# Start-up of the kernel rearranged: input loads and their semaphores split, tensor-engine idle products added, small-parameter work on the Vector engine spread over the first batch loop, zero row moved

A Trainium2 kernel in raw Bass, reviewed for correctness before it was run.

## The reference

~~~python
import numpy as np
import jax
import jax.numpy as jnp
def _softmax(x, axis=-1):
    return jax.nn.softmax(x, axis=axis)
def _gelu(x):
    return jax.nn.gelu(x, approximate=True)
def _silu(x):
    return jax.nn.silu(x)
def _sigmoid(x):
    return jax.nn.sigmoid(x)
def _layernorm(x, axis=-1, eps=1e-05):
    m = jnp.mean(x, axis=axis, keepdims=True)
    v = jnp.var(x, axis=axis, keepdims=True)
    return (x - m) / jnp.sqrt(v + eps)
def _scatter_add(tgt, idx, src, axis=0):
    return tgt.at[idx].add(src)
def _segment_sum(src, seg, n):
    return jax.ops.segment_sum(src, seg, n)
kernel_name = 'mk_metaformer_d1_conv_nchw1024_r4_504821'
def setup_inputs(seed: int=0):
    np.random.seed(seed)
    _w = jnp.asarray
    def _rec_inputs():
        import jax
        import jax.numpy as jnp
        _gk = jax.random.key(seed)
        x = -0.000125 + 0.9999 * jax.random.normal(jax.random.fold_in(_gk, 1), (8, 256, 16, 16), jnp.float32)
        return x
    x = _rec_inputs()
    def _L0_conv_setup():
        import jax, jax.numpy as jnp
        import numpy as np
        from jax import lax
        GROUPS = 32
        EPS = 1e-05
        def _bilinear_resize(img, oh, ow):
            H, W = (img.shape[-2], img.shape[-1])
            def idx(n_in, n_out):
                x = (jnp.arange(n_out, dtype=jnp.float32) + 0.5) * (n_in / n_out) - 0.5
                x = jnp.clip(x, 0.0, n_in - 1)
                i0 = jnp.floor(x).astype(jnp.int32)
                i1 = jnp.minimum(i0 + 1, n_in - 1)
                return (i0, i1, x - i0)
            r0, r1, tr = idx(H, oh)
            c0, c1, tc = idx(W, ow)
            top = img[..., r0, :]
            bot = img[..., r1, :]
            row = top + (bot - top) * tr[:, None]
            left = row[..., c0]
            right = row[..., c1]
            return left + (right - left) * tc
        key = jax.random.key(seed)
        ks = jax.random.split(key, 12)
        b, c, h, w = (8, 256, 16, 16)
        cg = c // GROUPS
        s = 1.0 / np.sqrt(cg)
        inp = {'x': jax.random.normal(ks[0], (b, c, h, w), jnp.float32), 'w1': jax.random.normal(ks[1], (cg, cg), jnp.float32) * s, 'b1': jax.random.normal(ks[2], (cg,), jnp.float32) * 0.01, 'gn_gamma': jnp.ones((cg,), jnp.float32), 'gn_beta': jnp.zeros((cg,), jnp.float32), 'w_dw': jax.random.normal(ks[3], (cg, 1, 3, 3), jnp.float32) * (1.0 / 3.0), 'b_dw': jax.random.normal(ks[4], (cg,), jnp.float32) * 0.01, 'w_pw': jax.random.normal(ks[5], (cg, cg), jnp.float32) * s, 'b_pw': jax.random.normal(ks[6], (cg,), jnp.float32) * 0.01, 'w_fp': jax.random.normal(ks[7], (cg, cg), jnp.float32) * s, 'b_fp': jax.random.normal(ks[8], (cg,), jnp.float32) * 0.01}
        return inp
    _L0_conv_all = _L0_conv_setup()
    _L0_conv_in = {k: v for k, v in _L0_conv_all.items() if k in ('w1', 'b1', 'gn_gamma', 'gn_beta', 'w_dw', 'b_dw', 'w_pw', 'b_pw', 'w_fp', 'b_fp')}
    del _L0_conv_all
    def _L0_ffn_setup():
        import jax, jax.numpy as jnp
        import numpy as np
        TOP_K = 2
        key = jax.random.key(seed)
        ks = jax.random.split(key, 6)
        B, L, D, E, F = (2, 512, 256, 8, 1024)
        x = jax.random.normal(ks[0], (B, L, D), dtype=jnp.float32)
        Wg = jax.random.normal(ks[1], (D, E), dtype=jnp.float32) * D ** (-0.5)
        W1 = jax.random.normal(ks[2], (E, D, F), dtype=jnp.float32) * D ** (-0.5)
        b1 = jnp.zeros((E, F), dtype=jnp.float32)
        W2 = jax.random.normal(ks[3], (E, F, D), dtype=jnp.float32) * F ** (-0.5)
        b2 = jnp.zeros((E, D), dtype=jnp.float32)
        return {'x': x, 'Wg': Wg, 'W1': W1, 'b1': b1, 'W2': W2, 'b2': b2}
    _L0_ffn_all = _L0_ffn_setup()
    _L0_ffn_in = {k: v for k, v in _L0_ffn_all.items() if k in ('Wg', 'W1', 'b1', 'W2', 'b2')}
    del _L0_ffn_all
    return {'x': x, 'L0_conv_w1': _L0_conv_in['w1'], 'L0_conv_b1': _L0_conv_in['b1'], 'L0_conv_gn_gamma': _L0_conv_in['gn_gamma'], 'L0_conv_gn_beta': _L0_conv_in['gn_beta'], 'L0_conv_w_dw': _L0_conv_in['w_dw'], 'L0_conv_b_dw': _L0_conv_in['b_dw'], 'L0_conv_w_pw': _L0_conv_in['w_pw'], 'L0_conv_b_pw': _L0_conv_in['b_pw'], 'L0_conv_w_fp': _L0_conv_in['w_fp'], 'L0_conv_b_fp': _L0_conv_in['b_fp'], 'L0_ffn_Wg': _L0_ffn_in['Wg'], 'L0_ffn_W1': _L0_ffn_in['W1'], 'L0_ffn_b1': _L0_ffn_in['b1'], 'L0_ffn_W2': _L0_ffn_in['W2'], 'L0_ffn_b2': _L0_ffn_in['b2']}
def reference(x, L0_conv_w1, L0_conv_b1, L0_conv_gn_gamma, L0_conv_gn_beta, L0_conv_w_dw, L0_conv_b_dw, L0_conv_w_pw, L0_conv_b_pw, L0_conv_w_fp, L0_conv_b_fp, L0_ffn_Wg, L0_ffn_W1, L0_ffn_b1, L0_ffn_W2, L0_ffn_b2):
    import jax
    import jax.numpy as jnp
    def _L0_conv_ref(x, w1, b1, gn_gamma, gn_beta, w_dw, b_dw, w_pw, b_pw, w_fp, b_fp):
        import jax, jax.numpy as jnp
        import numpy as np
        from jax import lax
        GROUPS = 32
        EPS = 1e-05
        def _bilinear_resize(img, oh, ow):
            H, W = (img.shape[-2], img.shape[-1])
            def idx(n_in, n_out):
                x = (jnp.arange(n_out, dtype=jnp.float32) + 0.5) * (n_in / n_out) - 0.5
                x = jnp.clip(x, 0.0, n_in - 1)
                i0 = jnp.floor(x).astype(jnp.int32)
                i1 = jnp.minimum(i0 + 1, n_in - 1)
                return (i0, i1, x - i0)
            r0, r1, tr = idx(H, oh)
            c0, c1, tc = idx(W, ow)
            top = img[..., r0, :]
            bot = img[..., r1, :]
            row = top + (bot - top) * tr[:, None]
            left = row[..., c0]
            right = row[..., c1]
            return left + (right - left) * tc
        b, c, h, w = x.shape
        cg = c // GROUPS
        bg = b * GROUPS
        gx = x.reshape(bg, cg, h, w)
        x_h = gx.mean(axis=3, keepdims=True)
        x_w = gx.mean(axis=2, keepdims=True)
        cat = jnp.concatenate([x_h, jnp.transpose(x_w, (0, 1, 3, 2))], axis=2)
        hw = jnp.einsum('oc,bcln->boln', w1, cat) + b1[None, :, None, None]
        xh_g, xw_g = (hw[:, :, :h], hw[:, :, h:])
        gated = gx * jax.nn.sigmoid(xh_g) * jax.nn.sigmoid(jnp.transpose(xw_g, (0, 1, 3, 2)))
        mu = gated.mean(axis=(-2, -1), keepdims=True)
        var = gated.var(axis=(-2, -1), keepdims=True)
        x1 = (gated - mu) / jnp.sqrt(var + EPS) * gn_gamma[None, :, None, None] + gn_beta[None, :, None, None]
        dw = lax.conv_general_dilated(gx, w_dw, window_strides=(1, 1), padding=((1, 1), (1, 1)), feature_group_count=cg, dimension_numbers=('NCHW', 'OIHW', 'NCHW'))
        dw = dw + b_dw[None, :, None, None]
        x2 = jnp.einsum('oc,bchw->bohw', w_pw, dw) + b_pw[None, :, None, None]
        freq_mag = jnp.abs(jnp.fft.rfft2(gx, norm='ortho'))
        fm = freq_mag.mean(axis=-1)
        fmap = _bilinear_resize(fm, h, w)
        freq_feat = fmap[:, None] * w_fp.sum(axis=1)[None, :, None, None] + b_fp[None, :, None, None]
        s1 = jax.nn.softmax(x1.mean(axis=(-2, -1)), axis=-1)
        s2 = jax.nn.softmax(x2.mean(axis=(-2, -1)), axis=-1)
        wts = jnp.einsum('bc,bchw->bhw', s1, x2) + jnp.einsum('bc,bchw->bhw', s2, x1)
        weights = wts[:, None] + freq_feat
        return (gx * jax.nn.sigmoid(weights)).reshape(b, c, h, w)
    def _L0_ffn_ref(x, Wg, W1, b1, W2, b2):
        import jax, jax.numpy as jnp
        import numpy as np
        TOP_K = 2
        b, l, d = x.shape
        E = Wg.shape[1]
        xt = x.reshape(b * l, d)
        N = xt.shape[0]
        S = jax.nn.sigmoid(xt @ Wg)
        G, I = jax.lax.top_k(S, TOP_K)
        h = jax.nn.gelu(jnp.einsum('nd,edf->enf', xt, W1) + b1[:, None, :])
        y = jnp.einsum('enf,efd->end', h, W2) + b2[:, None, :]
        combine = jnp.zeros((N, E), dtype=x.dtype).at[jnp.arange(N)[:, None], I].add(G)
        out = jnp.einsum('ne,end->nd', combine, y)
        return out.reshape(b, l, d)
    def _gn(v, G=32, eps=1e-05):
        B_, C_, H_, W_ = v.shape
        g = v.reshape(B_, G, C_ // G, H_, W_)
        m = jnp.mean(g, axis=(2, 3, 4), keepdims=True)
        s = jnp.var(g, axis=(2, 3, 4), keepdims=True)
        return ((g - m) / jnp.sqrt(s + eps)).reshape(v.shape)
    def _ln_c(v, eps=1e-06):
        m = jnp.mean(v, axis=1, keepdims=True)
        s = jnp.var(v, axis=1, keepdims=True)
        return (v - m) / jnp.sqrt(s + eps)
    def _ln_t(v, eps=1e-05):
        m = jnp.mean(v, axis=-1, keepdims=True)
        s = jnp.var(v, axis=-1, keepdims=True)
        return (v - m) / jnp.sqrt(s + eps)
    def _to_tokens(v):
        B_, C_, H_, W_ = v.shape
        return v.reshape(B_, C_, H_ * W_).transpose(0, 2, 1)
    def _from_tokens(t, like):
        B_, C_, H_, W_ = like.shape
        return t.transpose(0, 2, 1).reshape(B_, C_, H_, W_)
    x = x + _L0_conv_ref(_ln_c(x), L0_conv_w1, L0_conv_b1, L0_conv_gn_gamma, L0_conv_gn_beta, L0_conv_w_dw, L0_conv_b_dw, L0_conv_w_pw, L0_conv_b_pw, L0_conv_w_fp, L0_conv_b_fp)
    t = _to_tokens(x)
    t = t + _L0_ffn_ref(_ln_t(t), L0_ffn_Wg, L0_ffn_W1, L0_ffn_b1, L0_ffn_W2, L0_ffn_b2)
    x = _from_tokens(t, x)
    return x
_drawn_inputs = setup_inputs
def setup_inputs(seed=0):
    import zlib
    import numpy as np
    out = dict(_drawn_inputs(seed))
    spreads = {'L0_conv_gn_gamma': (1.0, 0.2),
     'L0_conv_gn_beta': (0.0, 0.1),
     'L0_ffn_b1': (0.0, 0.1),
     'L0_ffn_b2': (0.0, 0.1)}
    factors = {'L0_conv_b1': 155.131, 'L0_conv_b_dw': 6.02, 'L0_conv_b_pw': 12.567, 'L0_conv_b_fp': 2.799}
    for name, (base, spread) in spreads.items():
        noise = np.random.default_rng([zlib.crc32(name.encode()), seed]).standard_normal(out[name].shape)
        drawn = base * np.exp(spread * noise) if base else spread * noise
        out[name] = jnp.asarray(drawn.astype(out[name].dtype))
    for name, factor in factors.items():
        out[name] = (out[name] * factor).astype(out[name].dtype)
    return out
~~~

## The kernel before

This version passed the check below.

Parts that the change does not touch are left out, as marked.

~~~python
from contextlib import ExitStack
import numpy as np
import concourse.bass as bass
from concourse import mybir
ALU = mybir.AluOpType
ACT = mybir.ActivationFunctionType
AX_X = mybir.AxisListType.X
F32 = mybir.dt.float32
F16 = mybir.dt.float16
I32 = mybir.dt.int32
U32 = mybir.dt.uint32
U8 = mybir.dt.uint8
P = 128
B, C, H, W = 8, 256, 16, 16
PX = H * W
NTOK = B * PX
NBLK = NTOK // P
CG = 8
HALVES = C // P
NT = B * HALVES
PAD = H + 2
KW = W // 2 + 1
NF = H * KW
NMIX = 2 * NF + H + W
TAPS = 3
E, F, TOP_K = 8, 1024, 2
DC, FC = C // P, F // P
SLOTS_MOST = NTOK * TOP_K
TILES = SLOTS_MOST // P + E - 1
TCOL = TILES + 1
TROWS = NTOK + P
EPS_C, EPS_G = 1e-6, 1e-5
XS, WS, HS, GS = 64.0, 256.0, 16.0, 16384.0
LOW = -3e38
PIECE = DC * F
EXPERT = 4 * PIECE
EARLY = 4
FULL = SLOTS_MOST // P - (E - 1)
FIRST = [-(-FULL * p // E) for p in range(E)]
MADE_FIRST = -(-SLOTS_MOST // P // E)
ROWS = [P] * (SLOTS_MOST // P) + [P * (E - m) // E for m in range(1, E)]
QUARTERS = 4
NQ = E * QUARTERS
QF = F * DC // 2
NSTG = 4
QUARTERS_FIRST = QUARTERS
UNROLL = 4
LEAD = 3
NBIAS = 4
SCALES_BEHIND = 5
MULTIPLES = 1.5 * P * 2 ** 23
EARLY_GATES = 10
GATES_AT_ONCE = 3
DVE_GATES = 13
POOL_PADS = 6
TINY = 1e-30
def _columns(widths):
    at, out = 0, {}
    for name, n in widths:
        out[name] = slice(at, at + n)
        at += n
    return out, at
CONST, NCONST = _columns([("ident", P), ("blocks", P), ("resize", H), ("own", CG),
                          ("tiles", TCOL), ("before", E * E), ("steps", NBLK), ("token", NBLK), ("rev", E),
                          ("spare", 1), ("minusrow", 1), ("spread", P), ("dft", DC * NMIX)])
C16, NC16 = _columns([("ident", P), ("earlier", P), ("ones", P), ("bias", P), ("iota", P), ("tiles", TCOL)])
PAR, NPAR = _columns([("w1", CG), ("wpw", CG), ("wdw", 9), ("b1", 1), ("gamma", 1), ("beta", 1),
                      ("bdw", 1), ("bpw", 1), ("bfp", 1), ("betarow", CG), ("wfp", CG * CG),
                      ("bpwrow", P), ("wg", HALVES * E), ("b1e", E * FC)])
def build(nc, x_tok, const, const16, params, w1, w2, b2, out):
    with ExitStack() as ctx:
        def sb(name, shape, dt=F32):
            return ctx.enter_context(nc.sbuf_tensor(name, shape, dt))
        def sem(name):
            return ctx.enter_context(nc.semaphore(name))
        xn_rows = nc.dram_tensor("xn_rows", [TROWS, C], F32, kind="Internal").ap()
# ... lines 77 to 79 left out
        stg = late[:, 2 * (E - EARLY) * PIECE:].rearrange("p (s n) -> p s n", n=QF)
        xln_tok = late[:, 0:NBLK * C].rearrange("p (k c) -> p k c", c=C)
        o = NBLK * C
        xln_pad = late[:, o:o + NT * PAD * PAD].rearrange("p (t h w) -> p t h w", h=PAD, w=PAD)
        o += NT * PAD * PAD
        gated = late[:, o:o + NT * PX].rearrange("p (t n) -> p t n", n=PX)
        z = gated
        o += NT * PX
        mag = late[:, o:o + NT * NF].rearrange("p (t n) -> p t n", n=NF)
        zrow = late[:, o:o + C]
        o += NT * NF
        sg = late[:, o:o + NT * (H + W)].rearrange("p (t n) -> p t n", n=H + W)
        o += NT * (H + W)
        xt = sb("xt", [P, NBLK, C])
        fb = sb("fb", [P, 6144])
        cst = sb("cst", [P, NCONST])
        c16 = sb("c16", [P, NC16], F16)
        par = sb("par", [P, NPAR])
        b2t = sb("b2t", [P, NBIAS, C])
        b1t = sb("b1t", [P, NBIAS, FC])
# ... lines 100 to 179 left out
        found = sb("found", [P, TCOL])
        ps = ctx.enter_context(nc.psum_tensor("ps", [P, 8, 512], F32))
        WB = [0, 1]
        TAP_ORDER, TAP_BANK, BACK = [0, 1, 2, 3, 4, 6, 5, 7], [6, 7, 6, 7, 6, 7, 2, 7], [3, 5]
        xT_ps = ps[:, 0, 0:256]
        def h_ps(s):
            return ps[:, 1 + 2 * s:3 + 2 * s, :].rearrange("p b n -> p (b n)")
        def y_ps(s):
            return ps[:, 5 + s, :]
        const_in = sem("const_in")
        x_in = [sem(f"x_in{i}") for i in range(4)]
        stg_in = [sem(f"stg_in{i}") for i in range(NSTG)]
        bias_in = [sem(f"bias_in{i}") for i in range(NBIAS)]
        perm_done = sem("perm_done")
        spare_set = sem("spare_set")
        t_out = sem("t_out")
        xn_out = sem("xn_out")
        hi_done = sem("hi_done")
        x_logit_mm = sem("x_logit_mm")
        xlg_read = sem("xlg_read")
# ... lines 200 to 279 left out
        out_rows = out[0:NTOK, :].rearrange("(k p) c -> p k c", p=P)
        xn_dram = xn_rows[0:NTOK, :].rearrange("(k p) c -> p k c", p=P)
        x_dram = x_tok.rearrange("(k p) c -> p k c", p=P)
        col = lambda name, k=0: par[:, PAR[name].start + k:PAR[name].start + k + 1]
        cc = lambda name: cst[:, CONST[name]]
        inner = lambda t0, n: xln_pad[:, t0:t0 + n, 1:1 + H, 1:1 + W]
        block = ctx.enter_context(nc.Block())
        @block.sync
        def _(sp):
            sp.dma_start(x_t := xt[:, 0:4, :], x_dram[:, 0:4, :]).then_inc(x_in[0], 16)
            sp.dma_start(par[:, :], params).then_inc(const_in, 16)
            sp.dma_start(cst[:, :], const).then_inc(const_in, 16)
            sp.dma_start(c16[:, :], const16).then_inc(const_in, 16)
            for q in range(1, 4):
                sp.dma_start(xt[:, 4 * q:4 * q + 4, :], x_dram[:, 4 * q:4 * q + 4, :]).then_inc(x_in[q], 16)
            sp.wait_ge(spare_zero, 1)
            sp.dma_start(xn_rows[NTOK:TROWS, :], zrow).then_inc(spare_set, 16)
            sp.dma_start(out[NTOK:TROWS, :], zrow).then_inc(spare_set, 16)
            place, expert = sp.alloc_register("place"), sp.alloc_register("expert")
            def load(h):
                if h % QUARTERS == 0:
                    sp.reg_load(expert, perm[0:1, h // QUARTERS:h // QUARTERS + 1].bitcast(I32))
                e = sp.snap(expert, min_val=0, max_val=E - 1)
                if h >= NSTG:
# ... lines 304 to 331 left out
            for b in range(B):
                sp.wait_ge(t_done, b + 1)
                sp.dma_start(out_rows[:, 2 * b:2 * b + 2, :], xt[:, 2 * b:2 * b + 2, :]).then_inc(t_out, 16)
                if b == B - 2:
                    for early in range(B - 1):
# ... lines 337 to 352 left out
            sp.wait_ge(add_out, 16 * TILES)
        @block.gpsimd
        def _(pool):
            nc.gpsimd.memset(late[:, NBLK * C:NBLK * C + NT * PAD * PAD], 0.0).then_inc(pad_zero, 1)
            nc.gpsimd.memset(zrow, 0.0).then_inc(spare_zero, 1)
            nc.gpsimd.memset(minus_half[:, :], -0.5)
            nc.gpsimd.memset(fb[:, 1824:2848], 0.0)
            nc.gpsimd.memset(fb[:, 0:1024], 0.0).then_inc(pad_zero, 1)
            g = nc.gpsimd
            pool.wait_ge(const_in, 48)
            g.tensor_copy(turner[:, :, 0:P], cc("ident").unsqueeze(1).broadcast_to([P, HALVES, P])).then_inc(turner_set, 1)
            pool.wait_ge(pad_zero, 2)
            def scales(b):
                at = slice(2 * b, 2 * b + 2)
                pool.wait_ge(var_t, b + 1)
                g.tensor_scalar(shift64[:, at], tmv[:, at, 0], -1.0, None, ALU.mult)
                g.tensor_scalar(trs64[:, at], tmv[:, at, 1], EPS_G, 1.0 / XS ** 2, ALU.add, ALU.mult).then_inc(pool_step, 1)
                pool.wait_ge(pool_step, 2 * b + 1)
                g.tensor_tensor(out=trs64[:, at], in0=trs64[:, at], in1=minus_half[:, at], op=ALU.pow)\
                    .then_inc(pool_step, 1)
                pool.wait_ge(pool_step, 2 * b + 2)
                g.tensor_tensor(out=shift64[:, at], in0=shift64[:, at], in1=trs64[:, at], op=ALU.mult).then_inc(trs_done, 1)
            for b in range(POOL_PADS):
                pool.wait_ge(tr_copied, b + 1)
                g.tensor_copy(inner(2 * b, 2), xc[:, b % 2, :].rearrange("p (t h w) -> p t h w", t=2, w=W))\
                    .then_inc(padded, 1)
            for t in range(NT):
                pool.wait_ge(gate_sig, 1 if t < EARLY_GATES else 2)
                if t == 0:
                    pool.wait_ge(padded, POOL_PADS)
                if t == 2 * POOL_PADS:
                    pool.wait_ge(tr_copied, B)
                g.tensor_tensor(
                    out=gated[:, t].rearrange("p (h w) -> p h w", w=W), in0=xln_pad[:, t, 1:1 + H, 1:1 + W],
                    in1=sg[:, t, 0:H].unsqueeze(2).broadcast_to([P, H, W]), op=ALU.mult).then_inc(gate_row, 1)
            for t in range(DVE_GATES, NT):
                pool.wait_ge(gate_row, t + 1)
                gv = gated[:, t].rearrange("p (h w) -> p h w", w=W)
                g.tensor_tensor(out=gv, in0=gv, in1=sg[:, t, H:H + W].unsqueeze(1).broadcast_to([P, H, W]),
                                op=ALU.mult).then_inc(gate_col, 1)
            for u in range(NT // 2):
                if u % 2 == 0:
                    pool.wait_ge(fm_done, u // 2 + 1)
                if u >= 2:
                    pool.wait_ge(map_done, u - 1)
                for s in range(2):
                    t = 2 * u + s
# ... lines 400 to 405 left out
            for b in range(B - SCALES_BEHIND, B):
                scales(b)
            pool.wait_ge(table_done, 1)
            pool.wait_ge(spare_set, 32)
            pool.wait_ge(t_out, 16 * B)
            pool.wait_ge(xn_out, 16 * B)
            def gather(i):
                g = i % UNROLL
                if i >= UNROLL:
                    pool.wait_ge(xT_mm, i - (UNROLL - 1))
                nc.gpsimd.indirect_dma_start(
                    out=xg[0:ROWS[i], g, :], out_offset=None, in_=xn_rows,
                    in_offset=bass.IndirectOffsetOnAxis(ap=idx[0:ROWS[i], i:i + 1].bitcast(U32), axis=0),
                ).then_inc(g_in[g], 16)
            def add(i):
                if i > 0:
                    pool.wait_ge(add_out, 16 * i)
                pool.wait_ge(y_done, i + 1)
                nc.gpsimd.indirect_dma_start(
                    out=out, out_offset=bass.IndirectOffsetOnAxis(ap=idx[0:ROWS[i], i:i + 1].bitcast(U32), axis=0),
# ... lines 426 to 433 left out
        @block.scalar
        def _(act):
            def split_hi(h):
                act.wait_ge(stg_in[h % NSTG], 16 * (h // NSTG + 1))
                nc.scalar.activation(quarter(h, 0), staged(h), ACT.Copy, scale=WS).then_inc(hi_done, 1)
            def deviation(dst, var, eps, done):
                nc.scalar.activation(dst, var, ACT.Sqrt, bias=eps[:, 0:1]).then_inc(done, 1)
            def gate_sigmoids(g, tiles):
                act.wait_ge(gate_mm, g + 1)
                lines = ps[:, 4, tiles.start * (H + W):tiles.stop * (H + W)].rearrange("p (t n) -> p t n", n=H + W)
                nc.scalar.activation(sg[:, tiles, :], lines, ACT.Sigmoid, bias=col("b1"), scale=1.0 / H)\
                    .then_inc(gate_sig, 1)
            act.wait_ge(eps_set, 1)
            for b in range(2):
                act.wait_ge(var_c, b + 1)
                deviation(dev[:, 2 * b:2 * b + 2], mv[:, 2 * b:2 * b + 2, 1], eps_c, dev_c)
            act.wait_ge(exp_in, 1)
            nc.scalar.activation(prow[:, 2 * CG:3 * CG], prow[:, CG:2 * CG], ACT.Exp).then_inc(exp_done, 1)
            for b in range(B):
                if b + 2 < B:
                    act.wait_ge(var_c, b + 3)
                    deviation(dev[:, 2 * b + 4:2 * b + 6], mv[:, 2 * b + 4:2 * b + 6, 1], eps_c, dev_c)
                act.wait_ge(tr_done, b + 1)
                if b >= 2:
                    act.wait_ge(padded, b - 1)
                if b >= POOL_PADS:
                    nc.scalar.activation(inner(2 * b, 2), ps[:, b % 2, :].rearrange("p (t h w) -> p t h w", t=2, w=W),
                                         ACT.Copy)
                nc.scalar.activation(xc[:, b % 2, :], ps[:, b % 2, :], ACT.Copy).then_inc(tr_copied, 1)
                for t in (2 * b, 2 * b + 1):
                    act.wait_ge(dft_done, t + 1)
                    if t >= 2:
                        act.wait_ge(mag_done, t - 1)
                    nc.scalar.activation(rc[:, t, :], ps[:, 2 + t % 2, 2 * NF:NMIX], ACT.Copy)
                    nc.scalar.activation(sq[:, t % 2, :], ps[:, 2 + t % 2, 0:2 * NF], ACT.Square).then_inc(sq_done, 1)
                if b == EARLY_GATES // 2:
                    gate_sigmoids(0, slice(0, EARLY_GATES))
            def shift(u):
                act.wait_ge(taps_mm, TAP_ORDER.index(u) + 1)
                if u >= 4:
                    act.wait_ge(map_done, u - 3 if u < 6 else u - 1)
                for r in range(TAPS):
                    q = slice(32 * r, 32 * r + 32)
# ... lines 477 to 483 left out
            shift(0)
            act.wait_ge(exp_in, 2)
            nc.scalar.activation(s2r[:, 1, :], s2r[:, 0, :], ACT.Exp).then_inc(exp_done, 1)
            shift(1)
            shift(2)
            act.wait_ge(mag_done, NT)
            nc.scalar.activation(mag, mag, ACT.Sqrt).then_inc(root_done, 1)
            shift(3)
            act.wait_ge(var_g, 1)
            deviation(grs[:, :], gmv[:, :, 1], eps_g, dev_g)
            nc.scalar.activation(warm[:, :], eps_c, ACT.Sigmoid)
            def sigmoids(u):
                act.wait_ge(map_done, u + 1)
                for t in (2 * u, 2 * u + 1):
                    if t == 0:
                        act.wait_ge(coef_done, 5)
                    if t >= 2:
                        act.wait_ge(z_done, t - 1)
                    nc.scalar.activation(sig[:, t % 2, :], ps[:, WB[u % 2], (t % 2) * PX:(t % 2 + 1) * PX],
                                         ACT.Sigmoid, bias=bias[:, t:t + 1]).then_inc(sig_done, 1)
            def rows(b):
                act.wait_ge(trs_done, b + 1)
                for k in (2 * b, 2 * b + 1):
                    nc.scalar.activation(xn[:, k, :], xt[:, k, :], ACT.Identity, bias=shift64[:, k:k + 1],
                                         scale=trs64[:, k:k + 1]).then_inc(xn_done, 1)
            def turned_hi(n):
                act.wait_ge(xT_mm, n + 1)
                if n >= 2:
                    act.wait_ge(l1_mm, n - 1)
                nc.scalar.activation(cut(xT[:, n % 2, 0:C], n), cut(xT_ps, n), ACT.Copy).then_inc(xThi_done, 1)
            for u in range(B):
# ... lines 515 to 521 left out
            for h in range(QUARTERS_FIRST):
                split_hi(h)
            act.wait_ge(logit_done, 2)
            nc.scalar.activation(sgl[:, :, :], lg[:, :, :], ACT.Sigmoid, scale=1.0 / XS).then_inc(sigl_done, 1)
            nc.scalar.activation(scrap[:, :], eps_c, ACT.Gelu_apprx_tanh)
            turned_hi(0)
            for n in range(TILES):
# ... lines 529 to 531 left out
                for h in quarters_at(n):
                    if h == 3 * QUARTERS:
                        act.wait_ge(table_mm, 2)
                    split_hi(h)
                act.wait_ge(bias_in[n % NBIAS], 32 * (n // NBIAS + 1))
                act.wait_ge(l1_mm, n + 1)
                if n >= 2:
                    act.wait_ge(h_done, n - 1)
                for f in range(FC):
                    a = nc.scalar.activation(hid[:, s, f * P:f * P + ROWS[n]], h_ps(s)[:, f * P:f * P + ROWS[n]],
                                             ACT.Gelu_apprx_tanh, bias=b1t[:, n % NBIAS, f:f + 1],
                                             scale=1.0 / (XS * WS))
                a.then_inc(gelu_done, 1)
        @block.tensor
        def _(pe):
            ident = cc("ident")
            dft = cc("dft").rearrange("p (c n) -> p c n", c=DC)
            pe.wait_ge(const_in, 48)
            pe.wait_ge(small_ready, 1)
            for a in range(HALVES):
                m = pe.matmul(ps[:, 5, 0:E], w1d[:, :], par[:, PAR["wg"].start + a * E:PAR["wg"].start + (a + 1) * E],
                              start=(a == 0), stop=(a == HALVES - 1))
            m.then_inc(small_mm, 1)
            def x_logits(b):
                if b == 0:
                    pe.wait_ge(small_ready, 2)
                pe.wait_ge(tr_copied, b + 1)
                for k in range(2):
                    o = (2 * b + k) * E
                    for a in range(HALVES):
                        m = pe.matmul(ps[:, 7, o:o + E], xc[:, b % 2, a * PX + k * P:a * PX + (k + 1) * P],
                                      wgc[:, a, :], start=(b == 0 and k == 0 and a == 0), stop=(a == HALVES - 1),
# ... lines 564 to 566 left out
            def gate_lines(tiles):
# ... lines 568 to 570 left out
                pe.matmul(ps[:, 4, tiles.start * (H + W):tiles.stop * (H + W)], w1d[:, :],
                          rc[:, tiles, :].rearrange("p t n -> p (t n)"), start=True, stop=True).then_inc(gate_mm, 1)
            for b in range(B):
                pe.wait_ge(ln_done, b + 1)
# ... lines 575 to 594 left out
            gate_lines(slice(EARLY_GATES, NT))
            pe.wait_ge(tapw_done, 1)
            pe.wait_ge(padded, POOL_PADS)
            pe.wait_ge(tr_copied, B)
# ... lines 599 to 624 left out
            pe.matmul(ps[0:NT, 5, 128:256], ones_row[0:1, 0:NT],
                      par[0:1, PAR["bpwrow"]], start=False, stop=True).then_inc(small_mm, 1)
            for u in range(2, 4):
                taps(u)
            pe.wait_ge(small_ready, 4)
            pe.transpose(ps[:, 5, 256:256 + NT], s2r[:, 2, :], ident[0:NT, 0:NT]).then_inc(small_mm, 1)
            taps(4)
            taps(6)
            taps(5)
            pe.wait_ge(small_ready, 5)
            pe.matmul(ps[:, 5, 288:288 + NT], cc("blocks"), bterm[:, :], start=True, stop=True).then_inc(small_mm, 1)
            def back(b):
                if b == 0:
# ... lines 638 to 649 left out
                m.then_inc(zt_done, 1)
            for u in range(NT // 2):
                rest(u)
                if u == 2:
                    taps(7)
                if u >= 2:
                    back(u - 2)
            for b in range(B - 2, B):
                back(b)
            pe.wait_ge(sel_done, 1)
            ones16, before16 = c16[:, C16["ones"]], c16[:, C16["earlier"]]
            selv = sel16[:, :, :].rearrange("p k e -> p (k e)")
            pre = ps[:, 2, 0:(NBLK + 1) * E].rearrange("p (k e) -> p k e", e=E)
            pe.matmul(pre[:, 0:NBLK, :], before16, sel16[:, :, :], start=True, stop=False, skip_group_check=True)
            for k in range(NBLK):
                n = NBLK - k
                m = pe.matmul(pre[:, k + 1:NBLK + 1, :], ones16,
                              sel16[:, k:k + 1, :].broadcast_to([P, n, E]), start=False, stop=(k == NBLK - 1),
                              skip_group_check=True)
            m.then_inc(prefix_mm, 1)
            def table(v, n, bank):
# ... lines 671 to 692 left out
            def step(n):
# ... lines 694 to 696 left out
                if n in FIRST:
                    pe.wait_ge(lo_done, QUARTERS * FIRST.index(n) + DC)
                if one:
                    e1 = pe.snap(expert[n % UNROLL], min_val=0, max_val=E - 1)
# ... lines 701 to 706 left out
                def addresses(f, one, two):
# ... lines 708 to 710 left out
                    if two:
                        pe.lower_ap(piece(e2, 2 * PIECE + f * 2 * C, 2 * C))
                def first(f):
                    for c in range(DC):
                        dst = h_ps(s)[:, f * P:f * P + rows]
# ... lines 716 to 737 left out
                def wait_second():
                    if n - 2 in FIRST:
                        pe.wait_ge(lo_done, QUARTERS * (FIRST.index(n - 2) + 1))
                    pe.wait_ge(h_done, n - 1)
                apart = n == 2
# ... lines 743 to 763 left out
        def _(dve):
            v = nc.vector
            steps = [0]
            def link(ins):
                steps[0] += 1
                ins.then_inc(dve_step, 1)
                dve.wait_ge(dve_step, steps[0])
            def split_lo(h):
                dve.wait_ge(hi_done, h + 1)
                v.scalar_tensor_tensor(out=quarter(h, 1), in0=staged(h), scalar=WS, in1=quarter(h, 0),
                                       op0=ALU.mult, op1=ALU.subtract).then_inc(lo_done, 1)
            def diag(dst, row):
                return v.tensor_tensor(out=dst.rearrange("p (g c) -> p g c", c=CG),
                                       in0=cc("blocks").rearrange("p (g c) -> p g c", c=CG),
                                       in1=row.unsqueeze(1).broadcast_to([P, P // CG, CG]), op=ALU.mult)
            v.memset(eps_c, EPS_C)
            v.memset(eps_g, EPS_G).then_inc(eps_set, 1)
            v.memset(ones_row[:, :], 1.0)
            v.memset(texp[:, 0:MADE_FIRST], 0)
            v.memset(w1d[:, :], 1.0 / C).then_inc(small_ready, 1)
            def stats_c(b):
                if b % 2 == 0:
                    dve.wait_ge(x_in[b // 2], 16)
                for k in (2 * b, 2 * b + 1):
                    ins = v.bn_stats(bn6[:, k, :], xt[:, k, :])
                link(ins)
                for k in (2 * b, 2 * b + 1):
                    ins = v.bn_aggr(mv[:, k, :], bn6[:, k, :])
                ins.then_inc(var_c, 1)
            def norm_c(b):
                dve.wait_ge(dev_c, b + 1)
                link(v.reciprocal(rstd[:, 2 * b:2 * b + 2], dev[:, 2 * b:2 * b + 2]))
                for k in (2 * b, 2 * b + 1):
                    ins = v.tensor_scalar(xln_tok[:, k, :], xt[:, k, :], mv[:, k, 0:1], rstd[:, k:k + 1],
                                          ALU.subtract, ALU.mult)
                ins.then_inc(ln_done, 1)
            def power(t):
                dve.wait_ge(sq_done, t + 1)
                if t == 0:
                    dve.wait_ge(spare_set, 32)
                v.scalar_tensor_tensor(out=mag[:, t, :], in0=sq[:, t % 2, 0:NF], scalar=TINY, in1=sq[:, t % 2, NF:2 * NF],
                                       op0=ALU.max, op1=ALU.add).then_inc(mag_done, 1)
            for b in range(2):
                stats_c(b)
            norm_c(0)
            stats_c(2)
            norm_c(1)
            dve.wait_ge(const_in, 48)
            key, key_top = tot[:, 0:E], tot[:, E:2 * E]
            s1row, e1, m1 = prow[:, 0:CG], prow[:, 2 * CG:3 * CG], pcol[:, 0:1]
            link(v.tensor_reduce(out=m1, in_=par[:, PAR["betarow"]], axis=AX_X, op=ALU.max))
            v.tensor_scalar(prow[:, CG:2 * CG], par[:, PAR["betarow"]], m1, None, ALU.subtract).then_inc(exp_in, 1)
            dve.wait_ge(exp_done, 1)
            link(v.tensor_reduce(out=pcol[:, 1:2], in_=e1, axis=AX_X, op=ALU.add))
            link(v.reciprocal(pcol[:, 2:3], pcol[:, 1:2]))
            link(v.tensor_scalar(s1row, e1, pcol[:, 2:3], None, ALU.mult))
            v.tensor_tensor(out=prow[:, 3 * CG:4 * CG], in0=s1row, in1=par[:, PAR["wpw"]], op=ALU.mult)
            link(v.tensor_tensor(out=prow[:, 4 * CG:5 * CG], in0=s1row, in1=cc("own"), op=ALU.mult))
            vcol, s1col = pcol[:, 3:4], pcol[:, 4:5]
            v.tensor_reduce(out=vcol, in_=prow[:, 3 * CG:4 * CG], axis=AX_X, op=ALU.add)
            link(v.tensor_reduce(out=s1col, in_=prow[:, 4 * CG:5 * CG], axis=AX_X, op=ALU.add))
            v.tensor_scalar(pcol[:, 5:14], par[:, PAR["wdw"]], vcol, None, ALU.mult)
            link(v.tensor_scalar(pcol[:, 14:15], vcol, col("bdw"), None, ALU.mult))
            v.scalar_tensor_tensor(out=pcol[:, 15:16], in0=s1col, scalar=col("bpw"), in1=pcol[:, 14:15],
                                   op0=ALU.mult, op1=ALU.add)
            v.memset(tapw, 0.0).then_inc(dve_step, 1)
            steps[0] += 1
            dve.wait_ge(dve_step, steps[0])
            group = cc("blocks")[:, 0:P:CG]
            for k in range(TAPS * TAPS):
                ins = v.tensor_scalar(tapw[:, k % TAPS, k // TAPS * 32:k // TAPS * 32 + P // CG], group,
                                      pcol[:, 5 + k:6 + k], None, ALU.mult)
            ins.then_inc(tapw_done, 1)
            dve.wait_ge(small_mm, 1)
            for a in range(HALVES):
                v.tensor_tensor(out=wgc[:, a, :], in0=par[:, PAR["wg"].start + a * E:PAR["wg"].start + (a + 1) * E],
                                in1=ps[:, 5, 0:E], op=ALU.subtract)
            diag(w1d[:, :], par[:, PAR["w1"]]).then_inc(small_ready, 1)
            diag(wpwd[:, :], par[:, PAR["wpw"]])
            v.tensor_copy(tok16[:, :], cc("token"))
            link(v.tensor_reduce(out=prow[:, 5 * CG:6 * CG], in_=par[:, PAR["wfp"]].rearrange("p (o c) -> p o c", c=CG),
                                 axis=AX_X, op=ALU.add))
            diag(wfpd[:, :], prow[:, 5 * CG:6 * CG])
            for b in range(2, B):
                if b + 1 < B:
                    stats_c(b + 1)
                norm_c(b)
                power(2 * (b - 2))
                power(2 * (b - 2) + 1)
            def gate(t):
                dve.wait_ge(gate_row, t + 1)
                gv = gated[:, t].rearrange("p (h w) -> p h w", w=W)
                v.tensor_tensor(out=gv, in0=gv, in1=sg[:, t, H:H + W].unsqueeze(1).broadcast_to([P, H, W]),
                                op=ALU.mult).then_inc(gated_done, 1)
            def gate_stats(t):
                if t < DVE_GATES:
                    dve.wait_ge(gated_done, t + 1)
                else:
                    dve.wait_ge(gate_col, t - DVE_GATES + 1)
                return v.bn_stats(gbn6[:, t, :], gated[:, t, :])
            def gate_rows(first, end):
                for t in range(first, end):
                    if t < DVE_GATES:
# ... lines 867 to 874 left out
            v.tensor_tensor(out=xlg[:, :, :], in0=ps[:, 7, 0:NBLK * E].rearrange("p (k e) -> p k e", e=E),
                            in1=dev[:, :].unsqueeze(2).broadcast_to([P, NBLK, E]), op=ALU.mult).then_inc(xlg_read, 1)
            dve.wait_ge(padded, POOL_PADS)
            dve.wait_ge(tr_copied, B)
# ... lines 879 to 894 left out
            link(v.tensor_reduce(out=dwm[:, :], in_=s9v, axis=AX_X, op=ALU.add))
            v.tensor_scalar(dwm[:, :], dwm[:, :], 1.0 / PX, col("bdw"), ALU.mult, ALU.add).then_inc(small_ready, 1)
            dve.wait_ge(small_mm, 2)
            logits = ps[0:NT, 5, 128:256].rearrange("p (g c) -> p g c", c=CG)
            row = lambda n: s2r[:, n, :].rearrange("p (g c) -> p g c", c=CG)
# ... lines 900 to 902 left out
            gate_rows(2 * GATES_AT_ONCE, EARLY_GATES + 2)
            dve.wait_ge(exp_done, 2)
            link(v.tensor_reduce(out=s2s[:, 1, :], in_=row(1), axis=AX_X, op=ALU.add))
            link(v.reciprocal(s2s[:, 0, :], s2s[:, 1, :]))
# ... lines 907 to 909 left out
            for t in range(NT):
                ins = v.bn_aggr(gmv[:, t, :], gbn6[:, t, :])
            ins.then_inc(var_g, 1)
            def field(i):
                at = slice(i * NT // 4, (i + 1) * NT // 4)
# ... lines 915 to 920 left out
            v.tensor_scalar(grs[:, :], grs[:, :], col("gamma"), None, ALU.mult)
            dve.wait_ge(small_mm, 3)
            link(v.tensor_copy(s2c[:, :], ps[:, 5, 256:256 + NT]))
            link(v.tensor_tensor(out=coef[:, :], in0=s2c[:, :], in1=grs[:, :], op=ALU.mult))
            link(v.tensor_tensor(out=bterm[:, :], in0=coef[:, :], in1=gmv[:, :, 0], op=ALU.mult))
            link(v.scalar_tensor_tensor(out=bterm[:, :], in0=s2c[:, :], scalar=col("beta"), in1=bterm[:, :],
                                        op0=ALU.mult, op1=ALU.subtract))
            v.tensor_scalar(bterm[:, :], bterm[:, :], pcol[:, 15:16], None, ALU.add).then_inc(small_ready, 1)
            def weigh(t):
                if t >= 4:
                    dve.wait_ge(map_done, t // 2 - 1)
                v.tensor_scalar(coefw[:, t % 4, :], cc("blocks"), coef[:, t:t + 1], None, ALU.mult).then_inc(coef_done, 1)
            dve.wait_ge(dve_step, steps[0])
            for t in range(4):
                weigh(t)
            dve.wait_ge(small_mm, 4)
            v.tensor_scalar(bias[:, :], ps[:, 5, 288:288 + NT], col("bfp"), None, ALU.add).then_inc(coef_done, 1)
            field(1)
            def apply_gate(t):
# ... lines 940 to 951 left out
            def stats_t(b):
# ... lines 953 to 956 left out
                for k in (2 * b, 2 * b + 1):
                    ins = v.bn_aggr(tmv[:, k, :], bn6[:, k, :])
                ins.then_inc(var_t, 1)
            for b in range(B + 2):
                if b < B:
# ... lines 962 to 1028 left out
            def choose(dst, src):
                link(v.tensor_tensor(out=picked, in0=pick, in1=src.unsqueeze(1).broadcast_to([P, TOP_K, NBLK, E]),
                                     op=ALU.mult))
                link(v.tensor_reduce(out=dst, in_=picked, axis=AX_X, op=ALU.add))
            choose(psum_pick[:, 0], slot[:, :, :])
            near = found[:, 0:2 * NBLK].rearrange("p (a k) -> p a k", a=TOP_K)
            minus_row = gates[:, 0:2 * NBLK].rearrange("p (a k) -> p a k", a=TOP_K)
            link(v.tensor_scalar(near, psum_pick[:, 0], -(P - 1) / 2, MULTIPLES, ALU.add, ALU.add))
            v.tensor_scalar(place16[:, 1], near, MULTIPLES, 1.0 / P, ALU.subtract, ALU.mult)
            link(v.scalar_tensor_tensor(out=minus_row, in0=near, scalar=MULTIPLES, in1=psum_pick[:, 0],
                                        op0=ALU.subtract, op1=ALU.subtract))
            iota16, tiles16 = c16[:, C16["iota"]], c16[:, C16["tiles"]]
            over_tiles = lambda x, n: x.unsqueeze(2).broadcast_to([P, n, TCOL])
            flat = lambda x: x.rearrange("p a k -> p (a k)")
            link(v.tensor_scalar(place16[:, 0], minus_row, -1.0, None, ALU.mult))
            v.tensor_tensor(out=pay[:, :, 0, :], in0=tiles16.unsqueeze(1).broadcast_to([P, 2 * NBLK, TCOL]),
                            in1=over_tiles(flat(place16[:, 1]), 2 * NBLK), op=ALU.is_equal).then_inc(pay_done, 1)
            for a in range(TOP_K):
                half = slice(a * NBLK, (a + 1) * NBLK)
                v.tensor_tensor(out=hot[:, half, :], in0=iota16.unsqueeze(1).broadcast_to([P, NBLK, P]),
                                in1=place16[:, 0, a].unsqueeze(2).broadcast_to([P, NBLK, P]), op=ALU.is_equal)
# ... lines 1050 to 1078 left out
            def gate_pay():
                for n in (2, 3):
                    ins = v.tensor_tensor(out=pay[:, :, n, :], in0=pay[:, :, 0, :],
                                          in1=over_tiles(flat(place16[:, n]), 2 * NBLK), op=ALU.mult)
                ins.then_inc(hot_done, 1)
            for h in range(QUARTERS_FIRST - 1):
                split_lo(h)
# ... lines 1086 to 1095 left out
            def halves(n):
# ... lines 1097 to 1100 left out
                full_h, hi, lo = cut(hid[:, s, :], n), cut(hhi[:, s, :], n), cut(hlo[:, s, :], n)
                v.tensor_scalar(hi, full_h, HS, None, ALU.mult).then_inc(hhi_done, 1)
                dve.wait_ge(hhi_done, n + 1)
                v.scalar_tensor_tensor(out=lo, in0=full_h, scalar=HS, in1=hi, op0=ALU.mult, op1=ALU.subtract)\
# ... lines 1105 to 1171 left out
def kernel(**inputs):
# ... lines 1173 to 1179 left out
    par[:, PAR["w1"]] = np.tile(g["w1"].T, (n, 1))
    par[:, PAR["wpw"]] = np.tile(g["w_pw"].T, (n, 1))
    par[:, PAR["wdw"]] = np.tile(g["w_dw"].reshape(CG, 9), (n, 1))
    for name, key in (("b1", "b1"), ("gamma", "gn_gamma"), ("beta", "gn_beta"), ("bdw", "b_dw"), ("bpw", "b_pw"), ("bfp", "b_fp")):
        par[:, PAR[name]] = np.tile(g[key][:, None], (n, 1))
    par[:, PAR["betarow"]] = g["gn_beta"][None, :]
    par[:, PAR["wfp"]] = g["w_fp"].reshape(1, -1)
    par[:, PAR["bpwrow"]] = np.tile(g["b_pw"], n)[None, :]
# ... lines 1188 to 1198 left out
    aps = [nc.dram_tensor(k, v.shape, mybir.dt.from_np(v.dtype), kind="ExternalInput").ap() for k, v in arrays.items()]
    out = nc.dram_tensor("out", (TROWS, C), F32, kind="ExternalOutput").ap()
# ... lines 1201 to 1205 left out
~~~

## The change

The change shortens the time before the first batches flow. Parameters are loaded first, `x` comes in five pieces with smaller leading ones, and each constant array gets its own semaphore, so that an engine waits only for what it reads. The tensor engine runs throwaway products on `w1d` while it would otherwise wait, which keeps its clock up. The small softmax, tap-weight and diagonal work moves out of the Vector engine's prologue into iterations 2 to 6 of the batch loop. The zero row used to clear the spare DRAM rows moves from `mag` to `sg`, so the first `power` no longer waits for that DMA.

~~~diff
--- before.py
+++ after.py
@@ -52,8 +52,9 @@
 EARLY_GATES = 10
 GATES_AT_ONCE = 3
 DVE_GATES = 13
 POOL_PADS = 6
+X_ROWS = [(0, 2), (2, 4), (4, 8), (8, 12), (12, 16)]
 TINY = 1e-30
 def _columns(widths):
     at, out = 0, {}
     for name, n in widths:
@@ -85,10 +86,10 @@
         gated = late[:, o:o + NT * PX].rearrange("p (t n) -> p t n", n=PX)
         z = gated
         o += NT * PX
         mag = late[:, o:o + NT * NF].rearrange("p (t n) -> p t n", n=NF)
+        o += NT * NF
         zrow = late[:, o:o + C]
-        o += NT * NF
         sg = late[:, o:o + NT * (H + W)].rearrange("p (t n) -> p t n", n=H + W)
         o += NT * (H + W)
         xt = sb("xt", [P, NBLK, C])
         fb = sb("fb", [P, 6144])
@@ -185,10 +186,12 @@
         def h_ps(s):
             return ps[:, 1 + 2 * s:3 + 2 * s, :].rearrange("p b n -> p (b n)")
         def y_ps(s):
             return ps[:, 5 + s, :]
-        const_in = sem("const_in")
-        x_in = [sem(f"x_in{i}") for i in range(4)]
+        par_in = sem("par_in")
+        cst_in = sem("cst_in")
+        c16_in = sem("c16_in")
+        x_in = [sem(f"x_in{i}") for i in range(len(X_ROWS))]
         stg_in = [sem(f"stg_in{i}") for i in range(NSTG)]
         bias_in = [sem(f"bias_in{i}") for i in range(NBIAS)]
         perm_done = sem("perm_done")
         spare_set = sem("spare_set")
@@ -285,14 +288,14 @@
         inner = lambda t0, n: xln_pad[:, t0:t0 + n, 1:1 + H, 1:1 + W]
         block = ctx.enter_context(nc.Block())
         @block.sync
         def _(sp):
-            sp.dma_start(x_t := xt[:, 0:4, :], x_dram[:, 0:4, :]).then_inc(x_in[0], 16)
-            sp.dma_start(par[:, :], params).then_inc(const_in, 16)
-            sp.dma_start(cst[:, :], const).then_inc(const_in, 16)
-            sp.dma_start(c16[:, :], const16).then_inc(const_in, 16)
-            for q in range(1, 4):
-                sp.dma_start(xt[:, 4 * q:4 * q + 4, :], x_dram[:, 4 * q:4 * q + 4, :]).then_inc(x_in[q], 16)
+            sp.dma_start(par[:, :], params).then_inc(par_in, 16)
+            for q, (lo, hi) in enumerate(X_ROWS):
+                sp.dma_start(xt[:, lo:hi, :], x_dram[:, lo:hi, :]).then_inc(x_in[q], 16)
+                if q == 0:
+                    sp.dma_start(cst[:, :], const).then_inc(cst_in, 16)
+            sp.dma_start(c16[:, :], const16).then_inc(c16_in, 16)
             sp.wait_ge(spare_zero, 1)
             sp.dma_start(xn_rows[NTOK:TROWS, :], zrow).then_inc(spare_set, 16)
             sp.dma_start(out[NTOK:TROWS, :], zrow).then_inc(spare_set, 16)
             place, expert = sp.alloc_register("place"), sp.alloc_register("expert")
@@ -358,9 +361,9 @@
             nc.gpsimd.memset(minus_half[:, :], -0.5)
             nc.gpsimd.memset(fb[:, 1824:2848], 0.0)
             nc.gpsimd.memset(fb[:, 0:1024], 0.0).then_inc(pad_zero, 1)
             g = nc.gpsimd
-            pool.wait_ge(const_in, 48)
+            pool.wait_ge(cst_in, 16)
             g.tensor_copy(turner[:, :, 0:P], cc("ident").unsqueeze(1).broadcast_to([P, HALVES, P])).then_inc(turner_set, 1)
             pool.wait_ge(pad_zero, 2)
             def scales(b):
                 at = slice(2 * b, 2 * b + 2)
@@ -439,21 +442,23 @@
             def deviation(dst, var, eps, done):
                 nc.scalar.activation(dst, var, ACT.Sqrt, bias=eps[:, 0:1]).then_inc(done, 1)
             def gate_sigmoids(g, tiles):
                 act.wait_ge(gate_mm, g + 1)
+                act.wait_ge(spare_set, 32)
                 lines = ps[:, 4, tiles.start * (H + W):tiles.stop * (H + W)].rearrange("p (t n) -> p t n", n=H + W)
                 nc.scalar.activation(sg[:, tiles, :], lines, ACT.Sigmoid, bias=col("b1"), scale=1.0 / H)\
                     .then_inc(gate_sig, 1)
-            act.wait_ge(eps_set, 1)
-            for b in range(2):
+            def deviation_c(b):
                 act.wait_ge(var_c, b + 1)
                 deviation(dev[:, 2 * b:2 * b + 2], mv[:, 2 * b:2 * b + 2, 1], eps_c, dev_c)
+            act.wait_ge(eps_set, 1)
             act.wait_ge(exp_in, 1)
             nc.scalar.activation(prow[:, 2 * CG:3 * CG], prow[:, CG:2 * CG], ACT.Exp).then_inc(exp_done, 1)
+            nc.scalar.activation(warm[:, :], eps_c, ACT.Sqrt)
+            deviation_c(0)
             for b in range(B):
-                if b + 2 < B:
-                    act.wait_ge(var_c, b + 3)
-                    deviation(dev[:, 2 * b + 4:2 * b + 6], mv[:, 2 * b + 4:2 * b + 6, 1], eps_c, dev_c)
+                if b + 1 < B:
+                    deviation_c(b + 1)
                 act.wait_ge(tr_done, b + 1)
                 if b >= 2:
                     act.wait_ge(padded, b - 1)
                 if b >= POOL_PADS:
@@ -545,14 +550,20 @@
         @block.tensor
         def _(pe):
             ident = cc("ident")
             dft = cc("dft").rearrange("p (c n) -> p c n", c=DC)
-            pe.wait_ge(const_in, 48)
+            def idle_products(n):
+                for _ in range(n):
+                    m = pe.matmul(ps[:, 6, 0:P], w1d[:, :], w1d[:, :], start=True, stop=True)
+                return m
             pe.wait_ge(small_ready, 1)
+            idle_products(10)
+            pe.wait_ge(par_in, 16)
             for a in range(HALVES):
                 m = pe.matmul(ps[:, 5, 0:E], w1d[:, :], par[:, PAR["wg"].start + a * E:PAR["wg"].start + (a + 1) * E],
                               start=(a == 0), stop=(a == HALVES - 1))
-            m.then_inc(small_mm, 1)
+            idle_products(12).then_inc(small_mm, 1)
+            pe.wait_ge(cst_in, 16)
             def x_logits(b):
                 if b == 0:
                     pe.wait_ge(small_ready, 2)
                 pe.wait_ge(tr_copied, b + 1)
@@ -655,8 +666,9 @@
                 if u >= 2:
                     back(u - 2)
             for b in range(B - 2, B):
                 back(b)
+            pe.wait_ge(c16_in, 16)
             pe.wait_ge(sel_done, 1)
             ones16, before16 = c16[:, C16["ones"]], c16[:, C16["earlier"]]
             selv = sel16[:, :, :].rearrange("p k e -> p (k e)")
             pre = ps[:, 2, 0:(NBLK + 1) * E].rearrange("p (k e) -> p k e", e=E)
@@ -781,10 +793,11 @@
             v.memset(ones_row[:, :], 1.0)
             v.memset(texp[:, 0:MADE_FIRST], 0)
             v.memset(w1d[:, :], 1.0 / C).then_inc(small_ready, 1)
             def stats_c(b):
-                if b % 2 == 0:
-                    dve.wait_ge(x_in[b // 2], 16)
+                starts = [lo for lo, hi in X_ROWS]
+                if 2 * b in starts:
+                    dve.wait_ge(x_in[starts.index(2 * b)], 16)
                 for k in (2 * b, 2 * b + 1):
                     ins = v.bn_stats(bn6[:, k, :], xt[:, k, :])
                 link(ins)
                 for k in (2 * b, 2 * b + 1):
@@ -798,59 +811,75 @@
                                           ALU.subtract, ALU.mult)
                 ins.then_inc(ln_done, 1)
             def power(t):
                 dve.wait_ge(sq_done, t + 1)
-                if t == 0:
-                    dve.wait_ge(spare_set, 32)
                 v.scalar_tensor_tensor(out=mag[:, t, :], in0=sq[:, t % 2, 0:NF], scalar=TINY, in1=sq[:, t % 2, NF:2 * NF],
                                        op0=ALU.max, op1=ALU.add).then_inc(mag_done, 1)
-            for b in range(2):
-                stats_c(b)
-            norm_c(0)
-            stats_c(2)
-            norm_c(1)
-            dve.wait_ge(const_in, 48)
             key, key_top = tot[:, 0:E], tot[:, E:2 * E]
             s1row, e1, m1 = prow[:, 0:CG], prow[:, 2 * CG:3 * CG], pcol[:, 0:1]
+            vcol, s1col = pcol[:, 3:4], pcol[:, 4:5]
+            group = cc("blocks")[:, 0:P:CG]
+            def small_sums():
+                dve.wait_ge(exp_done, 1)
+                link(v.tensor_reduce(out=pcol[:, 1:2], in_=e1, axis=AX_X, op=ALU.add))
+                link(v.reciprocal(pcol[:, 2:3], pcol[:, 1:2]))
+                link(v.tensor_scalar(s1row, e1, pcol[:, 2:3], None, ALU.mult))
+                v.tensor_tensor(out=prow[:, 3 * CG:4 * CG], in0=s1row, in1=par[:, PAR["wpw"]], op=ALU.mult)
+                v.tensor_tensor(out=prow[:, 4 * CG:5 * CG], in0=s1row, in1=cc("own"), op=ALU.mult).then_inc(dve_step, 1)
+                steps[0] += 1
+            def small_columns():
+                dve.wait_ge(dve_step, steps[0])
+                v.tensor_reduce(out=vcol, in_=prow[:, 3 * CG:4 * CG], axis=AX_X, op=ALU.add)
+                link(v.tensor_reduce(out=s1col, in_=prow[:, 4 * CG:5 * CG], axis=AX_X, op=ALU.add))
+                v.tensor_scalar(pcol[:, 5:14], par[:, PAR["wdw"]], vcol, None, ALU.mult)
+                link(v.tensor_scalar(pcol[:, 14:15], vcol, col("bdw"), None, ALU.mult))
+                v.scalar_tensor_tensor(out=pcol[:, 15:16], in0=s1col, scalar=col("bpw"), in1=pcol[:, 14:15],
+                                       op0=ALU.mult, op1=ALU.add)
+                v.memset(tapw, 0.0).then_inc(dve_step, 1)
+                steps[0] += 1
+            def tap_weights(first, end):
+                dve.wait_ge(dve_step, steps[0])
+                for k in range(first, end):
+                    ins = v.tensor_scalar(tapw[:, k % TAPS, k // TAPS * 32:k // TAPS * 32 + P // CG], group,
+                                          pcol[:, 5 + k:6 + k], None, ALU.mult)
+                if end == TAPS * TAPS:
+                    ins.then_inc(tapw_done, 1)
+            def small_diagonals():
+                diag(wpwd[:, :], par[:, PAR["wpw"]])
+                v.tensor_copy(tok16[:, :], cc("token"))
+                link(v.tensor_reduce(out=prow[:, 5 * CG:6 * CG], axis=AX_X, op=ALU.add,
+                                     in_=par[:, PAR["wfp"]].rearrange("p (o c) -> p o c", c=CG)))
+                diag(wfpd[:, :], prow[:, 5 * CG:6 * CG])
+            dve.wait_ge(par_in, 16)
             link(v.tensor_reduce(out=m1, in_=par[:, PAR["betarow"]], axis=AX_X, op=ALU.max))
             v.tensor_scalar(prow[:, CG:2 * CG], par[:, PAR["betarow"]], m1, None, ALU.subtract).then_inc(exp_in, 1)
-            dve.wait_ge(exp_done, 1)
-            link(v.tensor_reduce(out=pcol[:, 1:2], in_=e1, axis=AX_X, op=ALU.add))
-            link(v.reciprocal(pcol[:, 2:3], pcol[:, 1:2]))
-            link(v.tensor_scalar(s1row, e1, pcol[:, 2:3], None, ALU.mult))
-            v.tensor_tensor(out=prow[:, 3 * CG:4 * CG], in0=s1row, in1=par[:, PAR["wpw"]], op=ALU.mult)
-            link(v.tensor_tensor(out=prow[:, 4 * CG:5 * CG], in0=s1row, in1=cc("own"), op=ALU.mult))
-            vcol, s1col = pcol[:, 3:4], pcol[:, 4:5]
-            v.tensor_reduce(out=vcol, in_=prow[:, 3 * CG:4 * CG], axis=AX_X, op=ALU.add)
-            link(v.tensor_reduce(out=s1col, in_=prow[:, 4 * CG:5 * CG], axis=AX_X, op=ALU.add))
-            v.tensor_scalar(pcol[:, 5:14], par[:, PAR["wdw"]], vcol, None, ALU.mult)
-            link(v.tensor_scalar(pcol[:, 14:15], vcol, col("bdw"), None, ALU.mult))
-            v.scalar_tensor_tensor(out=pcol[:, 15:16], in0=s1col, scalar=col("bpw"), in1=pcol[:, 14:15],
-                                   op0=ALU.mult, op1=ALU.add)
-            v.memset(tapw, 0.0).then_inc(dve_step, 1)
-            steps[0] += 1
-            dve.wait_ge(dve_step, steps[0])
-            group = cc("blocks")[:, 0:P:CG]
-            for k in range(TAPS * TAPS):
-                ins = v.tensor_scalar(tapw[:, k % TAPS, k // TAPS * 32:k // TAPS * 32 + P // CG], group,
-                                      pcol[:, 5 + k:6 + k], None, ALU.mult)
-            ins.then_inc(tapw_done, 1)
+            stats_c(0)
+            norm_c(0)
+            stats_c(1)
+            norm_c(1)
             dve.wait_ge(small_mm, 1)
             for a in range(HALVES):
                 v.tensor_tensor(out=wgc[:, a, :], in0=par[:, PAR["wg"].start + a * E:PAR["wg"].start + (a + 1) * E],
                                 in1=ps[:, 5, 0:E], op=ALU.subtract)
+            dve.wait_ge(cst_in, 16)
             diag(w1d[:, :], par[:, PAR["w1"]]).then_inc(small_ready, 1)
-            diag(wpwd[:, :], par[:, PAR["wpw"]])
-            v.tensor_copy(tok16[:, :], cc("token"))
-            link(v.tensor_reduce(out=prow[:, 5 * CG:6 * CG], in_=par[:, PAR["wfp"]].rearrange("p (o c) -> p o c", c=CG),
-                                 axis=AX_X, op=ALU.add))
-            diag(wfpd[:, :], prow[:, 5 * CG:6 * CG])
+            stats_c(2)
             for b in range(2, B):
+                power(2 * (b - 2))
                 if b + 1 < B:
                     stats_c(b + 1)
+                power(2 * (b - 2) + 1)
                 norm_c(b)
-                power(2 * (b - 2))
-                power(2 * (b - 2) + 1)
+                if b == 2:
+                    small_sums()
+                if b == 3:
+                    small_columns()
+                if b == 4:
+                    tap_weights(0, 4)
+                if b == 5:
+                    tap_weights(4, TAPS * TAPS)
+                if b == 6:
+                    small_diagonals()
             def gate(t):
                 dve.wait_ge(gate_row, t + 1)
                 gv = gated[:, t].rearrange("p (h w) -> p h w", w=W)
                 v.tensor_tensor(out=gv, in0=gv, in1=sg[:, t, H:H + W].unsqueeze(1).broadcast_to([P, H, W]),
@@ -1036,8 +1065,9 @@
             link(v.tensor_scalar(near, psum_pick[:, 0], -(P - 1) / 2, MULTIPLES, ALU.add, ALU.add))
             v.tensor_scalar(place16[:, 1], near, MULTIPLES, 1.0 / P, ALU.subtract, ALU.mult)
             link(v.scalar_tensor_tensor(out=minus_row, in0=near, scalar=MULTIPLES, in1=psum_pick[:, 0],
                                         op0=ALU.subtract, op1=ALU.subtract))
+            dve.wait_ge(c16_in, 16)
             iota16, tiles16 = c16[:, C16["iota"]], c16[:, C16["tiles"]]
             over_tiles = lambda x, n: x.unsqueeze(2).broadcast_to([P, n, TCOL])
             flat = lambda x: x.rearrange("p a k -> p (a k)")
             link(v.tensor_scalar(place16[:, 0], minus_row, -1.0, None, ALU.mult))
~~~

## The check

The check is the build for the chip, then a run in the instruction-level simulator with its race detector on. The run must end, and the outputs must be finite and agree with the reference within bounds. The ways it can end:

A. it passes
B. a data race: two accesses to the same memory (SBUF, PSUM or DRAM) that nothing orders, a PSUM bank conflict among them
C. a semaphore race: a wait that different increments can meet, or an increment or clear that is not ordered with a wait and can change what the wait sees
D. deadlock or hang: instructions wait on each other for ever, whether the build finds the cycle, the simulator stops, or the run times out
E. NaN or inf turns up in an output or on the way
F. wrong values: finite, but they differ from the reference by more than the check allows
G. a read of memory that was never written or still holds another tile's data, or an access out of bounds
H. the build refuses the kernel: no space, an operand or instruction that the hardware rules do not allow, or a check of the builder such as low-precision accumulation
I. the chip stops the program with an error

## The review, before the run

**Zero row.** `zrow` now starts at column 15680 of `late` (4096 + 5184 + 4096 + 2304). It covers 256 of the 512 columns of `sg`, which ends at 16192, below the staging area at 16384.
- The Pool memset precedes `spare_zero`, and SP waits for that before both DMAs.
- The only visible writer of `sg` is `gate_sigmoids`, which now has `act.wait_ge(spare_set, 32)`. Two DMAs of 16 make exactly 32.
- `mag` no longer shares bytes with `zrow`, so dropping the wait in `power(0)` is sound.

**Split constant semaphores.**
- Pool reads `cc("ident")` after `cst_in`.
- PE reads `wg` after `par_in`, and `ident` and `dft` after `cst_in`.
- DVE waits `par_in` before `betarow`. It waits `cst_in` before the first `diag`, so `own`, `blocks` and `token` inside the loop are covered.
- ACT reads `col("b1")` after `gate_mm`, which follows PE's `par_in`.
- `c16` is waited for on PE before `ones16`/`before16` and on DVE before `iota16`. DVE reads after `prefix_mm` would also be covered through PE. An earlier `c16` read in an elided line would be a race; the names visible in early work all come from `cst` or `par`.

**Input pieces.** `starts` is [0, 2, 4, 8, 12]. Batches 0, 1, 2, 4 and 6 wait on indices 0 to 4. Batches 3, 5 and 7 lie inside pieces already awaited.

**Idle products.** They read `w1d` after `small_ready` 1 and write bank 6.
- Bank 6 is next used by `taps`, on the same engine. Early transposes, DFT, gate lines, small sums and logits use banks 0–1, 2–3, 4, 5 and 7.
- `small_mm` is still incremented once, now on the last idle product, which is later in PE order than the bank 5 products. DVE overwrites `w1d` only after that wait.
- The values are finite. The Trainium skill's PSUM page says a starting matmul clears the written bits over its bank and quadrants. Later taps reuse bank 6 anyway, so each group must already start itself.

**Deadlock.** This place deserves the least trust, because ACT now prepares `dev` one batch ahead instead of two and `power` precedes `norm_c`.
- The start closes: `exp_in`, Exp, `deviation_c(0)` on `var_c` 1, `norm_c(0)`, `stats_c(1)`, `deviation_c(1)`, `norm_c(1)`.
- In DVE iteration b, `power(2b-4)` needs ACT iteration b-2, which needs `var_c` b. DVE has already given b+1.
- That sq needs PE work on batch b-2. Even if PE ran its DFT one batch late, `ln_done` b is already given.
- `norm_c(b)` needs `dev_c` b+1 from the start of ACT iteration b-1. ACT iteration b-2 must finish first; its last sq waits `mag_done` 2b-4, meaning `power(2b-5)`, done one DVE iteration earlier.
- `norm_c(7)` now stands behind `gate_sigmoids(0)` in ACT iteration 5. That needs only rc tiles 0–9 and a PE product issued before `ln_done` 8. The matching PE place is iteration 5 or 6, which needs at most `ln_done` 7.
- `spare_set` depends only on an unconditional Pool memset and SP issue.

**Linked steps on DVE.** `small_sums` and `small_columns` increment `dve_step` and raise `steps[0]` without waiting. The next `link` or explicit wait uses the full count, so no increment is missed. `tap_weights` waits after the `tapw` memset, and `tapw_done` is raised once, at `end == 9`.

**Later readers of moved results.** PE waits `tapw_done` before `taps`. `wpwd` and `wfpd` are made after `small_ready` 2 in both versions, so they never depended on it. DVE finishes them before `small_ready` 3.

**Same-engine reuse.** `warm` is written twice by ACT, with many cross-engine round trips between. `prow` now lives through batch 6; this is safe unless it shares storage in the elided allocations.

**Numerics and build.** The arithmetic that reaches the output is unchanged. Three semaphores are added net of one removed, and the new matmuls are 128×128 fp32 in one bank.

Chances: A 86%, B 5%, C 1%, D 4%, E 1%, F 1%, G 1%, H 1%, I 0%.

Forecast: A

## The result

The version passed the check. It also gave the right result on a Trainium2 chip.

## Why

The version passed, so the check found no ordering lost when the start-up was rearranged. These are the riskiest places. The slips named below were not run.

**Zero row.** `zrow` now takes the first 256 of the 512 columns of `sg`, which is tiles 0 to 7. `gate_sigmoids(0, slice(0, EARLY_GATES))` overwrites those tiles. The new `act.wait_ge(spare_set, 32)` holds that write until both DMAs that read `zrow` have landed (2 × 16). Dropping the wait from `power` without adding one on ACT would, in the code shown, have left the DMAs' reads and the Sigmoid's write unordered. Left in `power(0)`, the wait would still have ordered them, because ACT waits for `mag_done` before it reaches the Sigmoid.

**`w1d` under the idle products.** DVE rewrites `w1d` in `diag(w1d[:, :], par[:, PAR["w1"]])` after `dve.wait_ge(small_mm, 1)`. The increment now sits on the last idle product: `idle_products(12).then_inc(small_mm, 1)`. Left on the last `wg` product, it would have let `diag` write while twelve later products still read `w1d`. `small_mm` still rises once there, so the later waits for 2, 3 and 4 keep their meaning. The idle products write bank 6. In the code shown, its next user is `taps`, on the same engine.

**Start of ACT and DVE.** In ACT's code the wait for `exp_in` now precedes `deviation_c(0)`. In DVE's code the increment of `exp_in` now precedes `stats_c(0)` and `norm_c(0)`. The two moves belong together. With only the ACT move, DVE would stand at `dve.wait_ge(dev_c, b + 1)` in `norm_c(0)`, ahead of its `exp_in` increment. ACT would stand at `exp_in`, ahead of the deviation that raises `dev_c`.

**Batch loop.** DVE iteration b begins with `power(2 * (b - 2))`.
- It needs ACT's iteration b−2, whose head needs `var_c` ≥ b. `stats_c(b)` has already brought `var_c` to b+1.
- `norm_c(b)` needs `dev_c` ≥ b+1, from the head of ACT iteration b−1. For b ≥ 3 the last tile of ACT iteration b−2 waits for `mag_done` 2b−4, which `power(2b-5)` supplied one DVE iteration earlier.
- `ln_done` now rises after both powers. This would hang if PE needed `ln_done` b+1 before the DFT of batch b−2, or `ln_done` 8 before the first gate product. The PE lines that show this are left out; the run ended, so neither cycle exists.

**Split constants.** Each array has its own semaphore, and the visible first readers on DVE, PE and Pool wait for it: `par_in` before `betarow` and `wg`, `cst_in` before `ident`, `dft` and `blocks`, `c16_in` before `ones16` and `iota16`. ACT's read of `col("b1")` has no such wait of its own and is covered through `gate_mm`. Keeping one `const_in` and waiting for 16 would have been unsafe. The Trainium skill's page "DMA: Bandwidth & Descriptors" says that increments of a second DMA in flight can fill such a count before the first has landed.

**Input pieces.** `starts` is 0, 2, 4, 8, 12, so batches 0, 1, 2, 4 and 6 wait. Batches 3, 5 and 7 read inside a piece already awaited.

**Uncoupled steps.** The last increments of `dve_step` in `small_sums` and `small_columns` are not followed by a wait there, and both add to `steps[0]`. Without that addition, the next `link` could have been met by the earlier instruction instead of its own.

**Not settled.** The allocations of `tapw`, `prow` and `warm`, and any further readers of `c16`, are in left-out lines. For these the evidence is that the race detector found no conflict and the outputs agreed. No run shows how much time was gained, or whether each new wait is needed.

## On a chip

The version also gave the right result on a Trainium2 chip, and its speed stays open. The idle products are there to keep the array's clock up, and the Trainium skill's page "TensorE: Matmul & The Clock Gate" says the window that releases the clock runs freely and shifts from run to run; no timing is shown. The right result there also does not settle other interleavings of the engines.

## The review in hindsight

The forecast was right. The step that decided it was the count through the batch loop: "In DVE iteration b, `power(2b-4)` needs ACT iteration b-2, which needs `var_c` b. DVE has already given b+1." With the matching count for `norm_c(b)` and `mag_done`, this closed the new order of `power`, `stats_c` and `norm_c`. The check that `small_mm` now sits on the last idle product closed the rewrite of `w1d`.

One real flaw is in the deadlock part. "The matching PE place is iteration 5 or 6, which needs at most `ln_done` 7" was stated as a fact, but the call of the first `gate_lines` is in left-out lines. In the code shown it can only be inferred, as from `if b == EARLY_GATES // 2:` on ACT, and it should have been marked as an inference. The review also listed the start of ACT and DVE as a chain that closes, without saying that it closes only because the `exp_in` increment moved ahead of `norm_c(0)` on DVE.

## What to carry to other kernels

When a wait moves earlier on one engine, check that the increment it waits for also moved ahead of whatever that engine holds up on the other side. When extra readers of a buffer are added, check that the increment that frees the buffer comes after all of them. When scratch data moves to share bytes with another buffer, check that the new overwriter is ordered behind every reader of the scratch data. When one DMA semaphore shared by transfers in flight together is waited for in parts, give each transfer its own, because a partial count does not say which transfer landed.
